# A change to a kernel

A Trainium2 kernel in raw Bass. Each change is traced through the code before it is run; then its result is given, and at the end why.

## The kernel

This version passes the check below. Parts that the changes do not touch are left out, as marked.

~~~python
import concourse.bass as bass
from concourse import mybir
from contextlib import ExitStack, contextmanager
import math
F32 = mybir.dt.float32
BF16 = mybir.dt.bfloat16
U8 = mybir.dt.uint8
U32 = mybir.dt.uint32
ALU = mybir.AluOpType
ACT = mybir.ActivationFunctionType
AX = mybir.AxisListType
B, S, D = 16, 128, 128
NH, HD = 16, 8
P = 128
# ... lines 15 to 20 left out
SCORE_SCALE = float(HD) ** -0.5
MASKED = 100000.0
NEG = -1.0e30
# ... lines 24 to 26 left out
NCH = B * S // CH
@contextmanager
def cleared_semaphores(nc):
    taken = []
    def new_semaphore(name):
        taken.append(nc.alloc_semaphore(name=name))
# ... lines 33 to 36 left out
class Banks:
# ... lines 38 to 45 left out
    def bank(self, name):
        return self.banks[self.place[name][0]]
# ... lines 48 to 50 left out
    def wait_free(self, pe, name, i):
        k, value = self._value(name, i)
        pe.wait_ge(self.freed[k], value)
    def fill(self, ins, name):
        ins.then_inc(self.filled[self.place[name][0]], 1)
# ... lines 56 to 58 left out
    def free(self, ins, name):
        ins.then_inc(self.freed[self.place[name][0]], 1)
# ... lines 61 to 65 left out
        self.eng, self.sem, self.per_pass = eng, sem, per_pass
# ... lines 67 to 75 left out
class RowStats:
# ... lines 77 to 89 left out
    def scale(self, pool, first, last, rms=False, step=1):
# ... lines 91 to 125 left out
        self.row_stats.scale(pool, RowStats.KNOWN, B, rms=self.rms_gain is not None).then_inc(self.rstd_made, 1)
# ... lines 127 to 141 left out
            self.nc.tensor.transpose(self.banks[i][:, b % 4, :], self.xn[:, b, :], self.m["identity"][:, :]) \
# ... lines 143 to 161 left out
def first_layernorm(nc, m, tag, meanwhile):
    x, xnT, identity = m["x"], m["xnT"], m["identity"]
    with cleared_semaphores(nc) as new_semaphore, ExitStack() as ctx:
        def sem(name):
            return new_semaphore(f"{tag}_{name}")
# ... lines 167 to 199 left out
def cross_attention(nc, m, w, tag, meanwhile, masked_keys=False, causal=False, first=None, keys=None):
    if first is not None:
        first_layernorm(nc, m, tag + "_ln", first)
    x, xnT, ctxT, identity = m["x"], m["xnT"], m["ctxT"], m["identity"]
    kinds = range(2 * T) if keys is None else range(T, 2 * T)
    KINDS, AHEAD = len(kinds), 5 if keys is None else T
    with cleared_semaphores(nc) as new_semaphore, ExitStack() as ctx:
        def sb(name, shape):
            return ctx.enter_context(nc.sbuf_tensor(f"{tag}_{name}", shape, F32))
        def ps(name, shape):
            return ctx.enter_context(nc.psum_tensor(f"{tag}_{name}", shape, F32))
        def sem(name):
            return new_semaphore(f"{tag}_{name}")
# ... lines 213 to 255 left out
        ring = Banks(uses, [ps(f"ring{k}", [P, 4, S]) for k in range(3)], [sem(f"ring_filled{k}") for k in range(3)],
                     [sem(f"ring_freed{k}") for k in range(3)])
# ... lines 258 to 299 left out
        def _(pe):
            mm = nc.tensor.matmul
            def project(n):
# ... lines 303 to 309 left out
            def scores(b, c, half):
# ... lines 311 to 327 left out
                def rows(pair, g):
# ... lines 329 to 345 left out
            def flip(b):
# ... lines 347 to 362 left out
            def turn(c):
# ... lines 364 to 404 left out
        def _(act):
# ... lines 406 to 416 left out
            def exponentials(c, half):
# ... lines 418 to 421 left out
                nc.scalar.activation(probs[c % 2][:, 2 * pair:2 * pair + 2], scores2[:, :, :, :, :], ACT.Exp,
                                     scale=SCORE_SCALE).then_inc(exp_done, 1)
# ... lines 424 to 429 left out
            if masked_keys:
                for j in range(J):
                    nc.scalar.activation(key_mask[:, j, :, :], m["mask_bytes"][:, :, :].bitcast(U8), ACT.Identity,
                                         scale=w["mask_mult"][:, j:j + 1], bias=w["mask_add"][:, j:j + 1]) \
# ... lines 434 to 500 left out
def tempered_attention(nc, m, w, tag, meanwhile):
    x, xnT, ctxT, identity = m["x"], m["xnT"], m["ctxT"], m["identity"]
    KINDS, AHEAD = 4, 5
    PARTS = ((0, 12), (12, B))
    with cleared_semaphores(nc) as new_semaphore, ExitStack() as ctx:
        def sb(name, shape):
            return ctx.enter_context(nc.sbuf_tensor(f"{tag}_{name}", shape, F32))
        def ps(name, shape):
            return ctx.enter_context(nc.psum_tensor(f"{tag}_{name}", shape, F32))
        def sem(name):
            return new_semaphore(f"{tag}_{name}")
# ... lines 512 to 521 left out
        room = squares[1].rearrange("p g j t s -> p (g j t) s")
# ... lines 523 to 531 left out
        scores = [scores1, scores2]
# ... lines 533 to 599 left out
        def _(pe):
            mm = nc.tensor.matmul
            def project(n):
# ... lines 603 to 612 left out
            def measure(b, c, half):
# ... lines 614 to 625 left out
                def rows(pair, g):
# ... lines 627 to 643 left out
            def flip(b):
# ... lines 645 to 661 left out
            def turn_sums(c):
                pe.wait_ge(sums_stored, c + 1)
                nc.tensor.transpose(sums_ps[c % 2][:, 1, :], sums[:, :], identity[:, :]).then_inc(sums_turned, 1)
# ... lines 665 to 733 left out
            def turn(c):
# ... lines 735 to 798 left out
        def _(act):
            A = nc.scalar.activation
            def store(n):
# ... lines 802 to 806 left out
                else:
                    for j in range(J):
                        ins = A(k_heads[:, fours, t, j, :], source, ACT.Identity,
                                scale=m["parity"][:, j:j + 1], bias=w["bkj"][:, T * j + t:T * j + t + 1])
# ... lines 811 to 823 left out
            def store_means(part):
                act.wait_ge(sums_made, part + 1)
                for k, (mean, bias) in enumerate(((q_mean, w["bq"]), (k_mean, w["bk"]))):
                    for t in range(T):
                        n = B * (T * k + t)
                        ins = A(mean[:, t, batches(part)], net_ps[:, n:n + PARTS[part][1] - PARTS[part][0]], ACT.Identity,
                                scale=1.0 / S, bias=bias[:, t:t + 1])
# ... lines 831 to 845 left out
            def tempered_exponentials(c, pair):
# ... lines 847 to 849 left out
                A(probs[c % 2][:, 2 * pair:2 * pair + 2], scores[pair][:, :, :, :, :], ACT.Exp).then_inc(tempered_exped, 1)
# ... lines 851 to 890 left out
        def _(dve):
# ... lines 892 to 900 left out
            def shift(b):
                dve.wait_ge(max_flipped, b + 1)
                V.tensor_tensor(q_all[:, b, :, :], q_all[:, b, :, :],
                                side_ps[:, 0, :].unsqueeze(1).broadcast_to([P, T, S]), ALU.add).then_inc(q_shifted, 1)
# ... lines 905 to 908 left out
            def sum_rows(n):
                fours = slice(4 * (n // 2), 4 * (n // 2) + 4)
                if n % 2:
                    norm.wait_stored(dve, n // 2)
                    V.tensor_reduce(x_sums[:, fours], xnT[:, fours, :], AX.X, ALU.add).then_inc(rows_summed, 1)
                else:
                    V.tensor_reduce(ctx_sums[:, fours], ctxT[:, fours, :], AX.X, ALU.add).then_inc(rows_summed, 1)
# ... lines 916 to 946 left out
            def temper_queries(i):
                rows = q_all[:, 4 * i:4 * i + 4, :, :].rearrange("p b t s -> p (b t) s")
                factor = temper[:, 4 * i:4 * i + 4, :].rearrange("p b t -> p (b t)")
                V.tensor_tensor(rows, rows, factor.unsqueeze(2).broadcast_to([P, 4 * T, S]), ALU.mult).then_inc(q_tempered, 1)
# ... lines 951 to 1019 left out
def refine_experts(nc, m, w, tag, meanwhile):
    E, PAIRS, ITERS, DT = 8, 4, 2, 0.1
# ... lines 1022 to 1052 left out
    x, xnT, identity = m["x"], m["xnT"], m["identity"]
# ... lines 1054 to 1059 left out
    with cleared_semaphores(nc) as new_semaphore, ExitStack() as ctx:
        def sb(name, shape, dt=F32):
            return ctx.enter_context(nc.sbuf_tensor(f"{tag}_{name}", shape, dt))
        def sem(name):
            return new_semaphore(f"{tag}_{name}")
        def ps(name):
            return ctx.enter_context(nc.psum_tensor(f"{tag}_{name}", [P, CH], F32))
        def pair(name, shape, dt=F32):
# ... lines 1068 to 1141 left out
            def mm(out, lhs, rhs, start=True, stop=True):
                return nc.tensor.matmul(out, lhs, rhs, start=start, stop=stop)
# ... lines 1144 to 1247 left out
        def _(act):
# ... lines 1249 to 1292 left out
            A(sw_tanh[:, :], w["shared_weight"][:, :], ACT.Tanh, scale=0.5).then_inc(sw_made, 1)
            for i in range(NCH):
                norm.act(act, i)
            for n, it, c, g, r, part in steps():
# ... lines 1297 to 1314 left out
                if (r, part) == (1, BETA):
# ... lines 1316 to 1318 left out
                    for r_ in BRANCHES:
                        out = gated[BETA][r_][:, :]
                        A(out, out, ACT.Ln, bias=half[:, 0:1], scale=0.5).then_inc(logs_made, 1)
            stages(len(CONTROLS), 0)
        @block.vector
        def _(dve):
# ... lines 1325 to 1384 left out
            def answer(it, c):
                name, turn = f"refined_{it}{c}", turn_of("answer", it, c)
# ... lines 1387 to 1393 left out
                dve.wait_ge(x_set, turn + 1)
# ... lines 1395 to 1497 left out
def top1_experts(nc, m, w, tag, meanwhile, keys_ahead, values_ahead, last_keys, ahead_of):
    E, F2, GT = 14, 2, 4
    NT = B * S // P + E - 1
    NG = -(-NT // GT)
    LAG, RING, EARLY = 2, 5, 7
    W1, W2, B1, B2 = 0, F2 * P, 2 * F2 * P, 2 * F2 * P + F2
    x, xnT, identity = m["x"], m["xnT"], m["identity"]
    with cleared_semaphores(nc) as new_semaphore, ExitStack() as ctx:
        def sb(name, shape, dt=F32):
            return ctx.enter_context(nc.sbuf_tensor(f"{tag}_{name}", shape, dt))
        def sem(name):
# ... lines 1509 to 1515 stand in the diff
        in_row, steps, tiles, ends = sb("in_row", [P, E]), sb("over", [P, E, B]), sb("tiles", [P, E]), sb("ends", [P, E])
        offset, spread, place = sb("offset", [P, E]), sb("spread", [P, E, B]), sb("place", [P, B])
# ... lines 1518 to 1525 stand in the diff
        sorted_dram, y_dram = m["sorted_dram"], m["y_dram"]
        logits_ps, counts_ps = ps("logits_ps", [P, B, E]), ps("counts_ps", [P, 2, E])
        turn_ps = [ps(f"turn_ps{k}", [P, GT, P]) for k in range(2)]
        hidden_ps = [ps(f"hidden_ps{k}", [P, 4, P]) for k in range(2)]
        y_ps = [ps(f"y_ps{k}", [P, D]) for k in range(2)]
        logits_made, below_made, exps_made, in_row_made, counted = [
            sem(n) for n in ("logits_made", "below_made", "exps_made", "in_row_made", "counted")]
# ... lines 1533 to 1539 stand in the diff
        row_stats = RowStats(nc, m, new_semaphore, tag)
        norm = RowNorm(nc, m, new_semaphore, tag, rows, [turn_ps[0][:, :, :], turn_ps[1][:, :, :]] +
                       [hidden_ps[0][:, :, :], hidden_ps[1][:, :, :]], sb("away", [P, B]))
        ahead_made, ahead_stored, scattered_early = sem("ahead_made"), sem("ahead_stored"), sem("scattered_early")
        second, last = ahead_of
        ahead = [("keys", i, 0) for i in range(NCH)] + [("values", i, 0) for i in range(NCH)]
        ahead += [("last", i, t) for i in range(NCH) for t in range(T)]
        ahead_banks = [hidden_ps[0], hidden_ps[1], turn_ps[1]]
        block = ctx.enter_context(nc.Block())
        def group(g):
            return slice(GT * g, min(GT * g + GT, NT))
        @block.sync
        def _(sp):
            meanwhile(sp)
            sp.wait_ge(scattered_early, 16 * EARLY)
            sp.wait_ge(scattered, 16 * (B - EARLY))
# ... lines 1556 to 1587 stand in the diff
            mm = nc.tensor.matmul
            for i in range(NCH + 1):
                if i < NCH:
# ... lines 1591 to 1597 left out
            mm(counts_ps[:, 1, :], m["ones_sq"][:, :], in_row[:, :], start=True, stop=True)
            mm(counts_ps[:, 0, :], w["before"][:, :], in_row[:, :], start=True, stop=True).then_inc(counted, 1)
            for n, (kind, i, t) in enumerate(ahead):
                if n >= 3:
                    pe.wait_ge(ahead_stored, n - 2)
                if n == 2 * NCH:
                    pe.wait_ge(scattered_early, 16 * EARLY)
                bank, batches = ahead_banks[n % 3], slice(4 * i, 4 * i + 4)
                if kind == "keys":
                    ins = mm(bank[:, :, :], second["Wk2"][:, :], m["ctxT"][:, batches, :], start=True, stop=True)
                elif kind == "values":
# ... lines 1609 to 1613 left out
            def turn(g):
                pe.wait_ge(loaded[g], 16)
                if g == 1:
                    pe.wait_ge(ahead_stored, len(ahead))
# ... lines 1618 to 1624 stand in the diff
                pe.wait_ge(xs_stored, j // GT + 1)
                if j >= 2:
# ... lines 1627 to 1629 left out
                for f in range(F2):
                    ins = mm(hidden_ps[j % 2][:, f, :], held[j % RING][:, W1 + P * f:W1 + P * f + P],
                             xs[j // GT % 2][:, j % GT, :], start=True, stop=True)
                ins.then_inc(hidden_made, 1)
            def second_half(j):
                pe.wait_ge(gelu_made, F2 * (j + 1))
                if j >= 2:
                    pe.wait_ge(y_stored, j - 1)
# ... lines 1638 to 1651 left out
        def _(act):
# ... lines 1653 to 1657 left out
            for n, (kind, i, t) in enumerate(ahead):
                act.wait_ge(ahead_made, n + 1)
                bank, batches = ahead_banks[n % 3], slice(4 * i, 4 * i + 4)
                if kind == "last":
                    for j in range(J):
                        ins = A.activation(last_keys[:, batches, t, j, :], bank[:, :, :], ACT.Identity,
                                           scale=m["parity"][:, j:j + 1], bias=last["bk"][:, T * j + t:T * j + t + 1])
# ... lines 1665 to 1667 left out
            for j in range(NT):
# ... lines 1669 to 1671 left out
                for f in range(F2):
                    A.activation(hidden[j % 4][:, f, :], hidden_ps[j % 2][:, f, :], ACT.Gelu,
                                 bias=held[j % RING][:, B1 + f:B1 + f + 1]).then_inc(gelu_made, 1)
        @block.vector
        def _(dve):
# ... lines 1677 to 1679 left out
                return a.rearrange("p e b -> p b e")
            def each_expert(a):
# ... lines 1682 to 1687 stand in the diff
            V.tensor_tensor(below[:, :, :], logits_ps[:, :, :], each_expert(best[:, :]), ALU.subtract).then_inc(below_made, 1)
            dve.wait_ge(below_made, 1)
            own(V.scalar_tensor_tensor(rank[:, :, :], below[:, :, :], 0.0,
                                       w["from_last"][:, :].unsqueeze(1).broadcast_to([P, B, E]), ALU.is_ge, ALU.mult))
            own(V.tensor_reduce(first[:, :], rank[:, :, :], AX.X, ALU.max))
            own(V.tensor_tensor(by_batch(hot[:, :, :]), rank[:, :, :], each_expert(first[:, :]), ALU.is_equal))
            V.tensor_reduce(in_row[:, :], hot[:, :, :], AX.X, ALU.add).then_inc(in_row_made, 1)
# ... lines 1695 to 1702 left out
            own(V.scalar_tensor_tensor(offset[:, :], offset[:, :], float(P), counts_ps[:, 0, :], ALU.mult, ALU.add))
            own(V.tensor_tensor(offset[:, 1:E], offset[:, 1:E], running[:, 0:E - 1, B - 1], ALU.subtract))
            own(V.tensor_tensor(spread[:, :, :], running[:, :, :], each_batch(offset[:, :]), ALU.add))
            own(V.tensor_tensor(spread[:, :, :], spread[:, :, :], hot[:, :, :], ALU.mult))
            own(V.tensor_reduce(place[:, :], by_batch(spread[:, :, :]), AX.X, ALU.add))
            V.tensor_scalar(place_u[:, :], place[:, :], -1.0, None, ALU.add).then_inc(placed, 1)
            own(V.tensor_tensor(past[:, :, :], m["iota128"][:, 0:NT].unsqueeze(2).broadcast_to([P, NT, E]),
                                ends[:, :].unsqueeze(1).broadcast_to([P, NT, E]), ALU.is_ge))
            own(V.tensor_reduce(tile_f[:, :], past[:, :, :], AX.X, ALU.add))
            V.tensor_scalar(tile_u[:, 0:NT], tile_f[:, :], float(E - 1), None, ALU.min).then_inc(tiles_known, 1)
            dve.wait_ge(exps_made, 1)
# ... lines 1714 to 1725 stand in the diff
                    store_turned(j // GT + 1)
                if j >= LAG:
# ... lines 1728 to 1735 stand in the diff
                dve.wait_ge(added, 4 * i + 4)
                row_stats.take(dve, 4 * i, 4 * i + 4)
def gated_lora(nc, m, w, tag, meanwhile):
    E, R = 8, 16
    x, xnT, identity = m["x"], m["xnT"], m["identity"]
    with cleared_semaphores(nc) as new_semaphore, ExitStack() as ctx:
        def sb(name, shape):
            return ctx.enter_context(nc.sbuf_tensor(f"{tag}_{name}", shape, F32))
        def ps(name, shape):
            return ctx.enter_context(nc.psum_tensor(f"{tag}_{name}_ps", shape, F32))
# ... lines 1746 to 1750 left out
        flip_ps, out_ps = ps("flip", [P, 4, S]), [ps(f"out{k}", [P, 4, S]) for k in range(2)]
# ... lines 1752 to 1755 left out
        norm = RowNorm(nc, m, new_semaphore, tag, sb("xn", [P, B, D]), [out_ps[0][:, :, :], out_ps[1][:, :, :],
# ... lines 1757 to 1805 left out
        def _(dve):
# ... lines 1807 to 1817 left out
            V.tensor_tensor(below[:, :, :], gate_ps[:, :, 0:E], each_gate(neg_top), ALU.add).then_inc(below_made, 1)
# ... lines 1819 to 1822 left out
            for i in range(NCH):
                dve.wait_ge(projected, i + 1)
                V.tensor_tensor(low[i].rearrange("p q e r -> p (q e) r"),
                                low_ps[i].rearrange("p q (e r) -> p (q e) r", r=R),
                                gate[:, 4 * i:4 * i + 4, :].rearrange("p q e -> p (q e)").unsqueeze(2)
                                .broadcast_to([P, 4 * E, R]), ALU.mult).then_inc(low_made, 1)
            for i in range(NCH):
                add(i)
def two_attentions(nc, m, w, tag, meanwhile, fold_of, keys_ahead, values_ahead):
# ... lines 1832 to 1838 stand in the diff
             sorted((n + SKEW * c, c, name, a) for n, (name, a) in enumerate(STAGES) for c in range(NCH))]
    with cleared_semaphores(nc) as new_semaphore, ExitStack() as ctx:
        def sb(name, shape, dt=F32):
            return ctx.enter_context(nc.sbuf_tensor(f"{tag}_{name}_sb", shape, dt))
        def sem(name):
            return new_semaphore(f"{tag}_{name}")
        def ps(name):
            return ctx.enter_context(nc.psum_tensor(f"{tag}_{name}", Q4, F32))
        def chunk(name, shape=Q4, dt=F32):
            return [sb(f"{name}{c}", shape, dt) for c in range(NCH)]
        def room(n):
            spare = m["spare"][:, m["fold"].shape[1]:]
            return [spare[:, (NCH * n + c) * 4 * S:(NCH * n + c + 1) * 4 * S].rearrange("p (q s) -> p q s", q=4)
                    for c in range(NCH)]
        rows = sb("rows", [P, B, D])
        qT, kT, v, z, sT = chunk("qT"), chunk("kT"), chunk("v"), chunk("z"), chunk("sT")
        probs, probsT, hid = qT, kT, qT
# ... lines 1856 to 1869 stand in the diff
        work = Banks([(use, a, c) for name, a, c in ORDER for use in uses.get(name, ()) if (use, a) not in made_ahead], [ps(f"work{k}") for k in range(3)],
                     [sem(f"work_filled{k}") for k in range(3)], [sem(f"work_freed{k}") for k in range(3)])
        scores = Banks([(a, c) for name, a, c in ORDER if name == "scores"], [ps(f"scores{k}") for k in range(4)],
# ... lines 1873 to 1880 stand in the diff
        row_stats, fold_made = RowStats(nc, m, new_semaphore, tag), sem("fold_made")
        norm = RowNorm(nc, m, new_semaphore, tag, rows, [scores.banks[c][:, :, :] for c in range(NCH)],
# ... lines 1883 to 1885 left out
        def wide(row):
            return row[:, :].unsqueeze(1).broadcast_to(Q4)
# ... lines 1888 to 1893 left out
        def _(pool):
# ... lines 1895 to 1900 left out
            def keep_residual(a, c):
# ... lines 1902 to 1904 left out
                TT(out, out, wide(last_b) if a else wide(w["ln1_b"]), ALU.add).then_inc(res_made[c], 1)
# ... lines 1906 to 1918 left out
        def _(pe):
# ... lines 1920 to 1936 left out
            for name, a, c in ORDER:
# ... lines 1938 to 1948 left out
                elif name == "values":
                    if not a:
                        product("v", a, c, [(quarter(q), source[:, q, :], w["Wv1"][:, :]) for q in range(4)])
                elif name == "scores":
# ... lines 1953 to 1978 stand in the diff
                elif name == "pv":
                    work.wait_freed(pe, ("flip", a, c), 0)
                    if not a:
                        work.wait_freed(pe, ("v", a, c), 0)
                    product("pv", a, c, [(quarter(q), probsT[c][:, q, :], values[a][c][:, q, :]) for q in range(4)])
                elif name == "turn":
                    pe.wait_ge(normed[c], a + 1)
                    transposed("turned", a, c, z[c])
                elif name == "widen":
# ... lines 1988 to 1992 left out
            counts.wait_freed(pe, (1, NCH - 1), 0)
# ... lines 1994 to 1999 left out
        def _(act):
# ... lines 2001 to 2004 left out
            for name, a, c in ORDER:
# ... lines 2006 to 2014 left out
                elif name == "exp":
                    act.wait_ge(neg_max_made[c], a + 1)
# ... lines 2017 to 2028 left out
                elif name == "turn":
                    use = ("turned", a, c)
                    work.wait_filled(act, use, 0)
                    work.free(A.activation(sT[c][:, :, :], work.bank(use)[:, :, :], ACT.Identity,
                                           scale=w[f"ln{a + 1}_gain"][:, 0:1], bias=w[f"ln{a + 1}_shift"][:, 0:1]), use)
                elif name == "widen":
                    use = ("hid", a, c)
                    work.wait_filled(act, use, 0)
                    work.free(A.activation(hid[c][:, :, :], work.bank(use)[:, :, :], ACT.Relu, bias=w["fc1_b"][:, 0:1]), use)
            act.wait_ge(fold_made, 1)
            A.copy(m["fold"][:, :], counts.bank((1, NCH - 1)).rearrange("p a s -> p (a s)"))
        @block.vector
# ... lines 2041 to 2055 stand in the diff
                own(V.tensor_reduce(raw_max[c][:, :], scores.bank((a, c))[:, :, :], AX.X, ALU.max, negate=True))
                V.tensor_scalar(neg_max[c][:, :], raw_max[c][:, :], SCORE_SCALE, None, ALU.mult) \
                    .then_inc(neg_max_made[c], 1)
            def weigh(a, c):
                use = ("pv", a, c)
                scores.wait_freed(dve, (a, c), 0)
# ... lines 2062 to 2091 left out
                V.tensor_tensor(xs, xs, z[c][:, :, :], ALU.add).then_inc(added, 1)
                dve.wait_ge(added, c + 1)
                row_stats.take(dve, 4 * c, 4 * c + 4)
# ... lines 2095 to 2103 stand in the diff
                    weigh(a, c)
                elif name == "narrow":
                    narrow(a, c)
                elif name == "stats":
                    statistics(a, c)
                elif name == "add":
                    add(a, c)
def product_keys(nc, m, w, tag, meanwhile):
    H, K, GB, TERMS = 8, 32, 4, 4
    KK, WORK = K // GB, 4
    FAR = 1.0e30
    x, xnT, identity = m["x"], m["xnT"], m["identity"]
    with cleared_semaphores(nc) as new_semaphore, ExitStack() as ctx:
        def sb(name, shape):
            return ctx.enter_context(nc.sbuf_tensor(f"{tag}_{name}_sb", shape, F32))
        def sem(name):
            return new_semaphore(f"{tag}_{name}")
        def ps(name, shape):
            return ctx.enter_context(nc.psum_tensor(f"{tag}_{name}", shape, F32))
        spare, taken = m["spare"], [m["fold"].shape[1]]
# ... lines 2124 to 2134 left out
        others, top = carve([H, K]), carve([H, 2, 8])
# ... lines 2136 to 2168 left out
        def bank(use):
            return work_ps[place[use] % WORK]
        def wait_free(eng, use):
            n = place[use]
            if n >= WORK:
                eng.wait_ge(work_freed[n % WORK], n // WORK)
        def fill(ins, use):
            ins.then_inc(work_filled[place[use] % WORK], 1)
        def wait_filled(eng, use):
            eng.wait_ge(work_filled[place[use] % WORK], place[use] // WORK + 1)
        def free(ins, use):
            ins.then_inc(work_freed[place[use] % WORK], 1)
# ... lines 2181 to 2188 left out
        def _(pe):
# ... lines 2190 to 2217 left out
            def project_out(g):
# ... lines 2219 to 2221 left out
                for k in range(K):
                    for j in range(4):
                        rows = slice(K * j, K * j + K)
# ... lines 2225 to 2256 left out
        def _(act):
# ... lines 2258 to 2268 left out
            def spread(b):
# ... lines 2270 to 2274 left out
                for u in range(4):
                    rows = slice(K * u, K * u + K)
                    A.copy(blocks[rows, :, u, :], right_t[rows, :, :]).then_inc(blocks_made, 1)
# ... lines 2278 to 2301 left out
        def _(pool):
# ... lines 2303 to 2310 left out
            for b in range(B):
# ... lines 2312 to 2314 left out
                TT(pairs[:, :, 0:16].rearrange("p h (a c) -> p h a c", a=2),
                   top[:, :, 0, 0:2].unsqueeze(3).broadcast_to([P, H, 2, 8]),
                   top[:, :, 1, :].unsqueeze(2).broadcast_to([P, H, 2, 8]), ALU.add).then_inc(pairs_made, 1)
                TT(pairs[:, :, 16:28].rearrange("p h (a c) -> p h a c", a=6),
                   top[:, :, 0, 2:8].unsqueeze(3).broadcast_to([P, H, 6, 2]),
                   top[:, :, 1, 0:2].unsqueeze(2).broadcast_to([P, H, 6, 2]), ALU.add).then_inc(pairs_made, 1)
# ... lines 2321 to 2323 left out
                TT(factors[:, 1, :, 0:2 * K].rearrange("p h (f k) -> p h f k", k=K),
                   wide(second_sim[b % 2][:, :, :]), each(top[:, :, 0, 0:2]), ALU.add).then_inc(sums_made, 1)
                pool.wait_ge(parts_made, b + 1)
                TT(factors[:, 0, :, 2 * K:4 * K].rearrange("p h (f k) -> p h f k", k=K),
                   wide(others[:, :, :]), each(top[:, :, 1, 0:2]), ALU.add).then_inc(sums_made, 1)
# ... lines 2329 to 2337 left out
        def _(dve):
# ... lines 2339 to 2381 left out
            def turn(b):
# ... lines 2383 to 2415 left out
def bf16(constant):
    import numpy as np
    bits = np.ascontiguousarray(constant, np.float32).view(np.uint32) >> 16
    return np.ascontiguousarray(bits.astype(np.uint16)).view(np.float32)
def _layout(a):
# ... lines 2421 to 2426 left out
    neg = np.where(p[None, :] > p[:, None], NEG, 0.0)
# ... lines 2428 to 2468 left out
    full = MASKED / SCORE_SCALE
# ... lines 2470 to 2480 left out
GROUPS = ("l0", "l0f", "l1", "l1f", "l2", "l2f", "l2u", "l3", "l3f")
# ... lines 2482 to 2500 left out
def _layout_ffn(a, out):
# ... lines 2502 to 2505 left out
    E = 8
# ... lines 2507 to 2543 left out
    out["l1f_experts"] = np.concatenate([
        a["L1_ffn_w1"].transpose(1, 0, 2), a["L1_ffn_w2"].reshape(14, 2, P, P).transpose(2, 0, 1, 3).reshape(P, 14, 256),
# ... lines 2546 to 2558 stand in the diff
        out[f"l2_ln{n}_gain"] = a[f"L2_xattn_ln{n}_g"][:, None]
        out[f"l2_ln{n}_shift"] = a[f"L2_xattn_ln{n}_b"][:, None]
    out["l2_fc1_b"] = a["L2_xattn_fc1_b"][:, None]
# ... lines 2562 to 2568 left out
IN_PLACE_OF = {"l2f": "l0f", "l2u": "l1f", "l3": "l0"}
def build(nc, dram, where, out):
    with ExitStack() as ctx:
        m, group, loaded = {}, {}, {}
        for n, d in dram.items():
# ... lines 2574 to 2579 left out
            group[n] = ctx.enter_context(nc.sbuf_tensor(n + "_in", shape, d.dtype))
        for late, early in IN_PLACE_OF.items():
            group[late] = group[early]
        for n, d in dram.items():
            loaded[n] = ctx.enter_context(nc.semaphore(n + "_loaded"))
            if n not in GROUPS + ("common", "first"):
                m[n] = group[n]
        by_group = {g: {} for g in GROUPS}
        for name, (g, first, shape) in where.items():
# ... lines 2589 to 2599 left out
            else:
                by_group[g][name[len(g) + 1:]] = ap
        by_group["l2f"].update(by_group["l2u"])
        m["l1f_room"] = group["l1f"][:, :]
        m["spare"] = group["l1f"][:, dram["l2u"].shape[1]:]
        m["fold"] = m["spare"][:, 0:512]
        m["xnT"] = ctx.enter_context(nc.sbuf_tensor("xnT", [P, B, S], F32))
        for name, per_batch in (("row_stats", [6]), ("row_mean_var", [2]), ("row_var_eps", []), ("row_rstd", [])):
            m[name] = ctx.enter_context(nc.sbuf_tensor(name, [P, B] + per_batch, F32))
# ... lines 2609 to 2619 stand in the diff
                index = (slice(None), slice(0, dram[n].shape[1])) + tuple(slice(None) for _ in dram[n].shape[2:])
                partitions = slice(0, dram[n].shape[0])
                sp.dma_start(group[n][(partitions,) + index[1:]], dram[n]).then_inc(loaded[n], 16)
        def wait(sp, *names):
            for n in names:
                sp.wait_ge(loaded[n], 16)
# ... lines 2626 to 2634 left out
        run = [
            ("l0_xattn", cross_attention, "l0", dict(masked_keys=True, first=rest), lambda sp: wait(sp, "l0f")),
            ("l0_ffn", refine_experts, "l0f", {}, lambda sp: (load(sp, "l3"), wait(sp, "l1", "l2", "l3"))),
            ("l1_xattn", tempered_attention, "l1", {}, lambda sp: (load(sp, "l1f", "l2f"), wait(sp, "l1f"), fill_slots(sp))),
            ("l1_ffn", top1_experts, "l1f", {}, lambda sp: wait(sp, "l2f")),
            ("l2_xattn", two_attentions, "l2", dict(fold_of=by_group["l2f"]), lambda sp: (load(sp, "l2u"), wait(sp, "l2u"))),
# ... lines 2641 to 2645 left out
        for name, layer, tag, options, meanwhile in run:
            if name == "l1_ffn":
                ahead["last_keys"] = ctx.enter_context(nc.sbuf_tensor("last_keys", [P, B, T, J, S], F32))
                brief = ctx.enter_context(ExitStack())
                ahead["keys_ahead"], ahead["values_ahead"] = [
                    brief.enter_context(nc.sbuf_tensor(n, [P, B, S], F32)) for n in ("keys_ahead", "values_ahead")]
# ... lines 2652 to 2676 left out
~~~

## The check

Each version is built for the chip and then run in the instruction-level simulator with its race detector on. The run must end, and the outputs must be finite and agree with the reference within bounds. A version can fail by a data race, a semaphore race, a deadlock, NaN or inf, wrong values, a read of memory that it has not written, or a refusal by the build. The simulator fills memory that was never written with NaN and refuses most reads of bytes that still belong to an earlier tile.

## Change 1, to the kernel above

~~~diff
--- before.py
+++ after.py
@@ -1509,7 +1509,8 @@
             return new_semaphore(f"{tag}_{name}")
         def ps(name, shape):
             return ctx.enter_context(nc.psum_tensor(f"{tag}_{name}", shape, F32))
-        rows = sb("rows", [P, B, D])
+        numbered = sb("rows", [P, B, D + 1])
+        rows = numbered[:, :, 0:D]
         best, below, exps = sb("best", [P, B]), sb("below", [P, B, E]), sb("exps", [P, B, E])
         rank, first = sb("rank", [P, B, E]), sb("first", [P, B])
         hot, running = sb("hot", [P, E, B]), sb("running", [P, E, B])
@@ -1518,8 +1519,9 @@
         place_u = sb("place_u", [P, B], U32)
         past, tile_f, tile_u = sb("past", [P, NT, E]), sb("tile_f", [P, NT]), sb("tile_u", [P, 32], U32)
         total, weight = sb("total", [P, B]), sb("weight", [P, B])
-        sorted_sb = sb("sorted", [P, NT, D])
-        y_sb = sorted_sb
+        sorted_sb, token_u = sb("sorted", [P, NT, D + 1]), sb("token_u", [P, 32], U32)
+        spare_rows = sb("spare_rows", [P, 32])
+        y_sb = sorted_sb[:, :, 0:D]
         xs = [sb(f"xs{k}", [P, GT, P]) for k in range(2)]
         held = [sb(f"held{k}", [P, B2 + D]) for k in range(RING)]
         hidden = [sb(f"hidden{k}", [P, F2, P]) for k in range(4)]
@@ -1533,7 +1535,7 @@
         placed, tiles_known, scattered = sem("placed"), sem("tiles_known"), sem("scattered")
         loaded = [sem(f"loaded{g}") for g in range(NG)]
         turned, xs_stored, hidden_made, gelu_made = [sem(n) for n in ("turned", "xs_stored", "hidden_made", "gelu_made")]
-        fetched = sem("fetched")
+        fetched, numbers_kept, numbers_made = sem("fetched"), sem("numbers_kept"), sem("numbers_made")
         y_made, y_stored, y_written = sem("y_made"), sem("y_stored"), sem("y_written")
         gathered = [sem(f"gathered{i}") for i in range(NCH)]
         dve_step, added = sem("dve_step"), sem("added")
@@ -1556,32 +1558,23 @@
             for g in range(NG):
                 sp.dma_start(sorted_sb[:, group(g), :],
                              sorted_dram.rearrange("(j p) d -> p j d", p=P)[:, group(g), :]).then_inc(loaded[g], 16)
-            for g in range(NG):
-                sp.wait_ge(y_stored, group(g).stop)
-                sp.dma_start(y_dram.rearrange("(j p) d -> p j d", p=P)[:, group(g), :],
-                             y_sb[:, group(g), :]).then_inc(y_written, 16)
-            sp.wait_ge(y_written, 16 * NG)
+            sp.wait_ge(y_written, 16 * NT)
+            for i in range(NCH):
+                sp.dma_start(rows[:, 4 * i:4 * i + 4, :],
+                             y_dram[0:B * S].rearrange("(p b) d -> p b d", b=B)[:, 4 * i:4 * i + 4, :]).then_inc(gathered[i], 16)
         @block.gpsimd
         def _(pool):
             norm.pool(pool)
             pool.wait_ge(placed, 1)
+            pool.wait_ge(numbers_kept, 1)
             for b in range(B):
                 nc.gpsimd.indirect_dma_start(sorted_dram[:, :], bass.IndirectOffsetOnAxis(ap=place_u[:, b:b + 1], axis=0),
-                                             rows[:, b, :], None).then_inc(scattered_early if b < EARLY else scattered, 16)
-            pool.wait_ge(tiles_known, 1)
+                                             numbered[:, b, :], None).then_inc(scattered_early if b < EARLY else scattered, 16)
             for j in range(NT):
-                e = pool.value_load(tile_u[0:1, j:j + 1], min_val=0, max_val=E - 1)
-                if j >= RING:
-                    pool.wait_ge(y_stored, j - RING + 1)
-                nc.gpsimd.tensor_copy(held[j % RING][:, :], w["experts"][:, bass.ds(e, 1), :].rearrange("p a f -> p (a f)")) \
-                    .then_inc(fetched, 1)
-            pool.wait_ge(scattered_early, 16 * EARLY)
-            pool.wait_ge(scattered, 16 * (B - EARLY))
-            pool.wait_ge(y_written, 16 * NG)
-            for b in range(B):
-                nc.gpsimd.indirect_dma_start(rows[:, b, :], None, y_dram[:, :],
-                                             bass.IndirectOffsetOnAxis(ap=place_u[:, b:b + 1], axis=0)) \
-                    .then_inc(gathered[b // 4], 16)
+                pool.wait_ge(numbers_made, j // GT + 1)
+                pool.wait_ge(y_stored, j + 1)
+                nc.gpsimd.indirect_dma_start(y_dram[:, :], bass.IndirectOffsetOnAxis(ap=token_u[:, j:j + 1], axis=0),
+                                             y_sb[:, j, :], None).then_inc(y_written, 16)
             row_stats.scale_known(pool)
         @block.tensor
         def _(pe):
@@ -1618,7 +1611,7 @@
                 if g >= 2:
                     pe.wait_ge(xs_stored, g - 1)
                 for j in range(group(g).start, group(g).stop):
-                    ins = nc.tensor.transpose(turn_ps[g % 2][:, j % GT, :], sorted_sb[:, j, :], identity[:, :])
+                    ins = nc.tensor.transpose(turn_ps[g % 2][:, j % GT, :], sorted_sb[:, j, 0:D], identity[:, :])
                 ins.then_inc(turned, 1)
             def first_half(j):
                 pe.wait_ge(fetched, j + 1)
@@ -1682,6 +1675,7 @@
                 return a.unsqueeze(2).broadcast_to([P, B, E])
             def each_batch(a):
                 return a.unsqueeze(2).broadcast_to([P, E, B])
+            V.tensor_copy(numbered[:, :, D], w["token"][:, :]).then_inc(numbers_kept, 1)
             norm.dve(dve)
             dve.wait_ge(logits_made, 1)
             own(V.tensor_reduce(best[:, :], logits_ps[:, :, :], AX.X, ALU.max))
@@ -1714,12 +1708,24 @@
             own(V.tensor_reduce(total[:, :], exps[:, :, :], AX.X, ALU.add))
             own(V.reciprocal(weight[:, :], total[:, :]))
             dve.wait_ge(tiles_known, 1)
+            def fetch(j):
+                e = dve.value_load(tile_u[0:1, j:j + 1], min_val=0, max_val=E - 1)
+                if j >= RING:
+                    dve.wait_ge(y_stored, j - RING + 1)
+                V.tensor_copy(held[j % RING][:, :], w["experts"][:, bass.ds(e, 1), :].rearrange("p a f -> p (a f)")) \
+                    .then_inc(fetched, 1)
             def store_turned(g):
+                dve.wait_ge(loaded[g], 16)
+                number, spare_row = sorted_sb[:, group(g), D], spare_rows[:, group(g)]
+                own(V.scalar_tensor_tensor(spare_row, number, float(B * S), w["tile_base"][:, group(g)], ALU.is_ge, ALU.mult))
+                V.tensor_tensor(token_u[:, group(g)], number, spare_row, ALU.add).then_inc(numbers_made, 1)
                 dve.wait_ge(turned, g + 1)
                 if g >= 2:
                     dve.wait_ge(hidden_made, GT * (g - 1))
                 n = group(g).stop - group(g).start
                 V.tensor_copy(xs[g % 2][:, 0:n, :], turn_ps[g % 2][:, 0:n, :]).then_inc(xs_stored, 1)
+            for j in range(RING - LAG):
+                fetch(j)
             store_turned(0)
             for j in range(NT + LAG):
                 if j < NT and j % GT == 1 and j // GT + 1 < NG:
@@ -1728,8 +1734,10 @@
                     dve.wait_ge(y_made, j - LAG + 1)
                     V.tensor_tensor(y_sb[:, j - LAG, :], y_ps[(j - LAG) % 2][:, :],
                                     held[(j - LAG) % RING][:, B2:B2 + D], ALU.add).then_inc(y_stored, 1)
+                if j < NT - RING + LAG:
+                    fetch(j + RING - LAG)
             for i in range(NCH):
-                dve.wait_ge(gathered[i], 64)
+                dve.wait_ge(gathered[i], 16)
                 for b in range(4 * i, 4 * i + 4):
                     V.scalar_tensor_tensor(x[:, b, :], rows[:, b, :], weight[:, b:b + 1], x[:, b, :], ALU.mult, ALU.add) \
                         .then_inc(added, 1)
@@ -1832,7 +1840,7 @@
     x, xnT, ctxT, identity = m["x"], m["xnT"], m["ctxT"], m["identity"]
     Q4 = [P, 4, S]
     SKEW = 1
-    ATTEND = ("project", "values", "scores", "length", "mask", "top", "exp", "flip", "pv", "stats", "scale", "turn")
+    ATTEND = ("project", "values", "scores", "mask", "top", "exp", "flip", "pv", "stats", "scale", "turn")
     STAGES = [(name, a) for a in range(2) for name in ATTEND]
     STAGES += [("widen", 2), ("narrow", 2), ("stats", 2), ("scale", 2), ("add", 2)]
     ORDER = [(name, a, c) for _, c, name, a in
@@ -1856,14 +1864,14 @@
         keys = [kT, [keys_ahead[:, 4 * c:4 * c + 4, :] for c in range(NCH)]]
         values = [v, [values_ahead[:, 4 * c:4 * c + 4, :] for c in range(NCH)]]
         res = [[rows[:, 4 * c:4 * c + 4, :] for c in range(NCH)], room(0), room(1)]
-        nonzero, length = chunk("nonzero", [P, 4]), chunk("length", [4, 1])
-        neg = chunk("neg", [4, S], BF16)
+        nonzero, length = [room(1)[c][:, 0, :] for c in range(NCH)], chunk("length", [P, 1])
+        neg = chunk("neg", Q4, BF16)
         raw_max, neg_max = chunk("raw_max", [P, 4]), chunk("neg_max", [P, 4])
         sums, inv = chunk("sums", [P, 4]), chunk("inv", [P, 4])
         stats, mean_var = chunk("stats", [P, 4, 6]), chunk("mean_var", [P, 4, 2])
         var_eps, rstd = chunk("var_eps", [P, 4]), chunk("rstd", [P, 4])
         neg_mean, shift = chunk("neg_mean", [P, 4]), chunk("shift", [P, 4])
-        last_b = sb("last_b", [P, D])
+        last_b = m["spare"][:, m["fold"].shape[1] + 2 * NCH * 4 * S:][:, 0:D]
         uses = {"project": ("q", "k"), "values": ("v",), "flip": ("flip",), "pv": ("pv",),
                 "turn": ("turned",), "widen": ("hid",), "narrow": ("fc",)}
         made_ahead = [("k", 1), ("v", 1)]
@@ -1873,8 +1881,7 @@
                        [sem(f"scores_filled{k}") for k in range(4)], [sem(f"scores_freed{k}") for k in range(4)])
         counts = Banks([(a, c) for name, a, c in ORDER if name == "scores"], [ps("counts")],
                        [sem("counts_filled")], [sem("counts_freed")])
-        nonzero_made, length_made, neg_made, neg_max_made = [
-            [sem(f"{n}{c}") for c in range(NCH)] for n in ("nonzero_made", "length_made", "neg_made", "neg_max_made")]
+        neg_made, neg_max_made = [[sem(f"{n}{c}") for c in range(NCH)] for n in ("neg_made", "neg_max_made")]
         eps_added, rstd_made, normed, res_made = [
             [sem(f"{n}{c}") for c in range(NCH)] for n in ("eps_added", "rstd_made", "normed", "res_made")]
         shifted, added = sem("shifted"), sem("added")
@@ -1953,26 +1960,21 @@
                     work.wait_freed(pe, ("q", a, c), 0)
                     if not a:
                         work.wait_freed(pe, ("k", a, c), 0)
+                    counts.wait_free(pe, (a, c), 0)
+                    for q in range(4):
+                        ins = mm(counts.bank((a, c))[32 * q:32 * q + 32, 0, :], qT[c][:, q, 0:32], keys[a][c][:, q, :],
+                                 start=True, stop=True)
+                    counts.fill(ins, (a, c))
                     scores.wait_free(pe, (a, c), 0)
                     bank = scores.bank((a, c))
                     for q in range(4):
                         mm(bank[:, q, :], qT[c][:, q, :], keys[a][c][:, q, :], start=(q == 0), stop=False)
                     if a == 0:
                         mm(bank[:, :, :], m["ident_bf"][:, :], m["future_bf"][:, :, :], start=False, stop=False)
-                    counts.wait_free(pe, (a, c), 0)
-                    for q in range(4):
-                        ins = mm(counts.bank((a, c))[:, 0, q:q + 1], keys[a][c][:, q, :], qT[c][:, q, 0:1], start=True, stop=True)
-                    counts.fill(ins, (a, c))
-                elif name == "length":
-                    pe.wait_ge(nonzero_made[c], a + 1)
-                    mm(counts.bank((a, c))[0:4, 1, 0:1], nonzero[c][:, :], m["ones_sq"][:, 0:1],
-                       start=True, stop=True).then_inc(length_made[c], 1)
                 elif name == "mask":
                     pe.wait_ge(neg_made[c], a + 1)
-                    bank = scores.bank((a, c))
-                    for q in range(4):
-                        ins = mm(bank[:, q, :], m["pick_bf"][0:4, q, :], neg[c][:, :], start=False, stop=(q == 3))
-                    scores.fill(ins, (a, c))
+                    scores.fill(mm(scores.bank((a, c))[:, :, :], fold_of["first_rows_bf"][:, :], neg[c][:, :, :],
+                                   start=False, stop=True), (a, c))
                 elif name == "flip":
                     scores.wait_freed(pe, (a, c), 0)
                     transposed("flip", a, c, probs[c])
@@ -2041,15 +2043,12 @@
         def _(dve):
             V = nc.vector
             own = Chain(dve, dve_step, 0)
-            def count(a, c):
+            def mask_beyond_length(a, c):
                 counts.wait_filled(dve, (a, c), 0)
-                V.tensor_scalar(nonzero[c][:, :], counts.bank((a, c))[:, 0, 0:4], 0.0, None, ALU.not_equal) \
-                    .then_inc(nonzero_made[c], 1)
-            def measure_length(a, c):
-                dve.wait_ge(length_made[c], a + 1)
-                counts.free(V.tensor_copy(length[c][:, :], counts.bank((a, c))[0:4, 1, 0:1]), (a, c))
+                counts.free(V.tensor_scalar(nonzero[c][:, :], counts.bank((a, c))[:, 0, :], 0.0, None, ALU.not_equal), (a, c))
                 counts.wait_freed(dve, (a, c), 0)
-                V.tensor_scalar(neg[c][:, :], m["iota128"][0:4, :], length[c][:, 0:1], NEG, ALU.is_ge, ALU.mult) \
+                own(V.tensor_reduce(length[c][:, :], nonzero[c][:, :], AX.X, ALU.add))
+                V.tensor_scalar(neg[c][:, :, :], fold_of["key_of_row"][:, :, :], length[c][:, 0:1], NEG, ALU.is_ge, ALU.mult) \
                     .then_inc(neg_made[c], 1)
             def top(a, c):
                 scores.wait_filled(dve, (a, c), 0)
@@ -2095,9 +2094,7 @@
             norm.dve(dve)
             for name, a, c in ORDER:
                 if name == "scores":
-                    count(a, c)
-                elif name == "length":
-                    measure_length(a, c)
+                    mask_beyond_length(a, c)
                 elif name == "top":
                     top(a, c)
                 elif name == "pv":
@@ -2546,13 +2543,19 @@
         a["L1_ffn_b1"].reshape(14, 2, P).transpose(2, 0, 1), np.broadcast_to(a["L1_ffn_b2"][None], (P, 14, P))], axis=2)
     out["l1f_before"] = (p[:, None] < p[None, :]).astype(f)
     out["l1f_steps"] = np.broadcast_to(float(P) * np.arange(B, dtype=f), (P, B))
+    out["l1f_token"] = (B * p[:, None] + np.arange(B)[None, :]).astype(f)
+    out["l1f_tile_base"] = np.broadcast_to(float(P) * np.arange(B + 13, dtype=f), (P, B + 13))
+    out["l1f_slot_fill"] = np.concatenate([np.eye(P), B * S + p[:, None]], axis=1).astype(f)
     out["l1f_from_last"] = np.broadcast_to(14 - np.arange(14, dtype=f), (P, 14))
     out["l3f_weight"] = a["L3_ffn_weight"].T
     out["l3f_gate"] = a["L3_ffn_gate_w"].T
     out["l3f_down"] = a["L3_ffn_lora_U"].reshape(P, P).T
     out["l3f_up"] = a["L3_ffn_lora_V"].transpose(0, 2, 1).reshape(P, P)
     out["iota128"] = np.broadcast_to(np.arange(P, dtype=f), (P, P))
-    out["pick_bf"] = bf16(np.broadcast_to(np.eye(4)[:, :, None], (4, 4, P)))
+    out["l2f_first_rows_bf"] = bf16(np.broadcast_to(p[:, None] % 32 == 0, (P, P)))
+    key_of_row = np.full((P, 4, P), -1.0, f)
+    key_of_row[32 * np.arange(4), np.arange(4)] = np.arange(P)
+    out["l2f_key_of_row"] = key_of_row
     for n in ("Wq1", "Wk1", "Wv1", "Wq2", "Wk2", "Wv2", "fc1_w", "fc2_w"):
         out["l2_" + n] = a["L2_xattn_" + n]
     for n in (1, 2):
@@ -2609,11 +2612,11 @@
         stored = ctx.enter_context(nc.semaphore("stored"))
         slots_filled = ctx.enter_context(nc.semaphore("slots_filled"))
         slots = B * S + 13 * P
-        m["sorted_dram"] = nc.dram_tensor("sorted_rows", [slots, D], F32).ap()
-        m["y_dram"] = nc.dram_tensor("expert_rows", [slots, D], F32).ap()
+        m["sorted_dram"] = nc.dram_tensor("sorted_rows", [slots, D + 1], F32).ap()
+        m["y_dram"] = nc.dram_tensor("expert_rows", [B * S + slots, D], F32).ap()
         def fill_slots(sp):
             sp.dma_start(m["sorted_dram"].rearrange("(j p) d -> p j d", p=P),
-                         m["identity"][:, :].unsqueeze(1).broadcast_to([P, slots // P, D])).then_inc(slots_filled, 16)
+                         by_group["l1f"]["slot_fill"].unsqueeze(1).broadcast_to([P, slots // P, D + 1])).then_inc(slots_filled, 16)
             sp.wait_ge(slots_filled, 16)
         def load(sp, *names):
             for n in names:
~~~

### Trace

**1. Inventory, in diff order.**
- `rows` becomes a view `numbered[:, :, 0:D]` of a [128,16,129] buffer.
- `sorted_sb` widens to [128,29,129]; `token_u` and `spare_rows` (both [P,32]) are new; `y_sb` is a view of `sorted_sb`.
- Semaphores `numbers_kept` and `numbers_made` are new.
- SP: the y stores go and four plain loads into `rows` come in. Pool: the expert fetches and gathers go, and 29 scatters into `y_dram` come in.
- PE transposes `0:D`. DVE writes the token column, computes `token_u` and fetches experts. `gathered` is waited at 16.
- Attention: stage `length` goes. `nonzero` and `last_b` move into spare memory, `neg` is [P,4,S], counts are [32,128] outputs, and the mask is one matmul.
- Constants `token`, `tile_base`, `slot_fill`, `first_rows_bf` and `key_of_row` are added and `pick_bf` goes. The DRAM tables change size.

**2. Token numbering.** `token` is `B*p + b`, so partition p, batch b carries 16p+b. The read-back view `"(p b) d -> p b d", b=B` places row 16p+b at [p,b], the same map. The largest token is 2047, exact in fp32 and below 2048.

**3. Padding rows.** Tiles: NT = 16+13 = 29, slots = 2048+1664 = 3712 = 29·128. A fill row holds 2048+p in column D. `(number is_ge 2048) * tile_base` gives 128j, and the sum is 2048+128j+p, at most 2048+3584+127 = 5759. `y_dram` has 2048+3712 = 5760 rows, so the last index fits. Real tokens get 0 added. All destinations are distinct, so the scatters need no order among themselves.

**4. Is the filler loaded before `fill_slots`?** The run list has `load(sp, "l1f", "l2f"), wait(sp, "l1f"), fill_slots(sp)`. The source is [P,129], broadcast to [P,29,129], matching the destination. The later scatter is [P,129] into rows of 129.

**5. Column D before the scatter.** DVE's `tensor_copy(numbered[:, :, D], ...)` increments `numbers_kept`; Pool waits for 1 as well as for `placed`. The normalisation writes only columns 0..127.

**6. `store_turned(g)`.** DVE waits for `loaded[g]` at 16 before reading `sorted_sb[:, group(g), D]`. `own(...)` chains `spare_row` before the add, and the add increments `numbers_made`. y additions write only `0:D`, so the number survives. The last group is 28..28, one column; `token_u` and `spare_rows` have 32 and `tile_base` has B+13 = 29.

**7. Expert fetch on DVE.** Fetches 0,1,2 come first. Iteration j fetches k=j+3 while j<26, so k ends at 28. At j=0,1, k=3,4 fill empty slots. At j=2, k=5 takes slot 0, still read by the y addition of tile 0; that addition was issued just before and `wait_ge(y_stored, 1)` requires it complete. At j=25, k=28 waits for 24, and the addition of tile 23 gives 24. The PE and ACT reads of that slot precede `y_made` for the tile. The wait for `tiles_known` covers `value_load`.

**8. Can DVE block itself?** At iteration j it waits `y_made` ≥ j-1, that is tile j-2. Before that, j+3 experts are fetched, so even `first_half(j+2)` could run. For `store_turned(2)` at j=5 it waits `hidden_made` ≥ 4, with 8 experts fetched. `loaded[g]` needs SP, which needs only the Pool scatters, and these no longer stand beside expert copies. PE's `turn(1)` waits on `ahead_stored`; the printed waiter on `ahead_made` is ACT, though the stores' increments are left out. No cycle appears.

**9. y path.** Pool waits `numbers_made` ≥ j//4+1 and `y_stored` ≥ j+1: for j=0, 1 and 1; for j=28, 8 and 29. Each scatter adds 16, and SP waits for 16·29=464, the full total, which is the only sound count on this shared semaphore, since no scatter waits for an earlier one. SP then overwrites `rows`; it waited on both scatter totals earlier, so those reads of `numbered` are finished. Each `gathered[i]` has one DMA, so 16 is right. The removed Pool waits for scatters and `tiles_known` guarded only removed work.

**10. Counts matmul.** lhsT is [128,32], rhs is [128,128], output is partitions 32q..32q+31 by 128 columns. The four outputs start at 0/32/64/96, each in its own quadrant. The Trainium skill's PSUM page says `first_mm` clears the bank's bits only over the quadrants written, so the starts do not disturb each other. All 128 partitions are written before DVE reads [:,0,:]. Row 32q is query 0 of quarter q against all keys, the old quantity.

**11. Length and mask.** The reduction counts nonzeros per row. `key_of_row` holds 0..127 at (32q, q) and -1 elsewhere; -1 is never ≥ a count, so those products are zero. `first_rows_bf` sums rows 0,32,64,96 to every query, so quarter q gets exactly its own mask. N is 4·128=512, one bank. `stop=True` and `fill` sit on this one matmul, after the scores started the bank.

**12. Order in counts.** PE waits `counts.wait_free` before writing; DVE's `tensor_scalar` frees, then `counts.wait_freed` precedes the reduction. Does waiting for counts before scores deadlock? DVE frees the previous use at its own earlier `scores` entry, in the same ORDER, and needs only that fill. The final fold still waits for the last use freed.

**13. Shared spare memory.** `nonzero[c]` lies in `room(1)[c]`, which is `res[2]`. That residual belongs to the second attention's output, reached from `neg_made` through mask, top, exp and pv, so the count is read first. The exact Pool waits are left out. `neg[c]` for a=1 is rewritten after DVE's `top(0,c)` waited for the scores fill made by the reading matmul.

**14. `last_b`.** It sits at spare columns 512+4096=4608..4735. The experts alone give 14·(256+256+2+128)=8988 columns in l1f; the spare is what lies beyond l2u. The l2u width is left out, so the fit cannot be formed. The l2u load stays below the spare.

**15. Constants and space.** `l2f` is waited on during l1_ffn, before the attention. The bf16 reinterpretation of a grouped name lies in left-out lines, as does the width of the l0f buffer it shares. l1f grows by 16+29+129=174 columns (696 B), `neg` by 3072 B; `pick_bf` returns 1024 B and `last_b` 512 B. The total cannot be formed.

**16. Weighing.** No printed line yields a fault. The riskiest new access is the DVE overwrite of `held[k % RING]`, closed by `dve.wait_ge(y_stored, j - RING + 1)`. Remaining doubt lies in the spare width, bf16 naming and total space, all of which would fail as a build refusal. The forecast is a pass.

Verdict before the run: it passes the check (chance of passing: 80 in 100).

### Result

The version passed the check. It also gave the right result on a Trainium2 chip.

## Why change 1 passed

A near version failed with a data race:

~~~text
RaceCondition: Single-core race (core 0)
WRITE(expert_rows) without proper synchronization with prior op WRITE(expert_rows) that updates l1f_y_written to 32, but this WRITE only waited on l1f_y_written >= 0 since its last clear or decrement (68 increments before that are not counted). Both are SDMA packets (numbered per (queue, engine) ring, over the whole run, in the order their producers registered them): prior is packet #17 on SWDGE queue 0 (qPoolDynamic) engine 7; current is packet #19 on SWDGE queue 0 (qPoolDynamic) engine 7: same ring (engine 7), but no packet from #17 up to (not including) #19 carries DMB or WB, and a bit on t [cut]
[cut]
~~~

From that version to this one (the hunks that bear on the fault; 3 others are left out):

~~~diff
--- before.py
+++ after.py
@@ -1716,5 +1717,7 @@
             def store_turned(g):
                 dve.wait_ge(loaded[g], 16)
-                V.tensor_copy(token_u[:, group(g)], sorted_sb[:, group(g), D]).then_inc(numbers_made, 1)
+                number, spare_row = sorted_sb[:, group(g), D], spare_rows[:, group(g)]
+                own(V.scalar_tensor_tensor(spare_row, number, float(B * S), w["tile_base"][:, group(g)], ALU.is_ge, ALU.mult))
+                V.tensor_tensor(token_u[:, group(g)], number, spare_row, ALU.add).then_inc(numbers_made, 1)
                 dve.wait_ge(turned, g + 1)
                 if g >= 2:
@@ -2542,4 +2545,5 @@
     out["l1f_steps"] = np.broadcast_to(float(P) * np.arange(B, dtype=f), (P, B))
     out["l1f_token"] = (B * p[:, None] + np.arange(B)[None, :]).astype(f)
+    out["l1f_tile_base"] = np.broadcast_to(float(P) * np.arange(B + 13, dtype=f), (P, B + 13))
     out["l1f_slot_fill"] = np.concatenate([np.eye(P), B * S + p[:, None]], axis=1).astype(f)
     out["l1f_from_last"] = np.broadcast_to(14 - np.arange(14, dtype=f), (P, 14))
~~~

The easiest place to break is the set of 29 Pool scatters into `y_dram`. They follow one another with waits on `numbers_made` and `y_stored` but none on `y_written`, so no scatter waits for an earlier one to land. The Trainium skill's DMA page says that two DMAs on the same queue are not ordered in completion, so with no completion wait between them their destination rows must differ.

They do differ here. A padding slot carries 2048+p, and `scalar_tensor_tensor(spare_row, number, float(B * S), w["tile_base"]..., ALU.is_ge, ALU.mult)` yields 128j for it. The following add gives 2048+128j+p, at most 5759 in a table of 5760 rows. Real tokens are below 2048, get 0 added and occur once each.

The near version copied the number unchanged, as the `-` line of the diff shows; the size of its table is not printed. Padding rows at the same p in two tiles therefore went to the same row. Its message reports two writes of `expert_rows` on one SWDGE ring, with `y_written` waited only at >= 0. The prior write takes the semaphore to 32, so it is likely tile 1's scatter; the later tile is not named. SP reads back only `y_dram[0:B * S]`, so the shared rows held no output data. The rule comes from the message and the DMA page.

The trace in hindsight. The forecast was right. Step 3 decided it: it computed 2048+128j+p, checked 5759 against 5760 rows and concluded that the scatters need no mutual order.

Step 8 is false in "SP, which needs only the Pool scatters": `meanwhile(sp)` comes first and there waits for `l2f`. That load was issued earlier, so no cycle follows.

Step 16 named the `held` overwrite as the riskiest access, while the near run shows that it was the scatter destinations. The `held` wait itself was traced correctly.

Steps 8, 13, 14 and 15 left doubts on unprinted lines: ACT's increments, Pool's waits, the spare width, and bf16 naming with total space. The pass settles them for this build and simulator run. The chip run, reported separately, gave the right result.

To carry over. When several indirect scatters are issued with no completion wait between them, compute the destination rows of the padding entries as well as the real ones, across all scatters, and check that they are distinct and fit the table.
